# A change to a kernel

A Trainium2 kernel in raw Bass. Each change is traced through the code before it is run; then its result is given, and at the end why.

## The inputs

From the reference program:

~~~python
kernel_name = 'mk_sandwich_d1_jaxref_r8_d82a95'
~~~

The reference program's inputs, by name, type and shape:

~~~text
L0_attn_hidden_states: float32 [2, 1024, 128]
L0_attn_w_q: float32 [128, 128]
L0_attn_w_k: float32 [128, 128]
L0_attn_w_v: float32 [128, 128]
L0_attn_w_b: float32 [128, 4]
L0_attn_conv_q_w: float32 [128, 4]
L0_attn_conv_k_w: float32 [128, 4]
L0_attn_conv_v_w: float32 [128, 4]
L0_attn_fir1: float32 [128, 1]
L0_attn_fir3: float32 [128, 3]
L0_attn_fir7: float32 [128, 7]
L0_attn_fir15: float32 [128, 15]
L0_attn_fir31: float32 [128, 31]
L0_attn_gate_w1: float32 [156, 256]
L0_attn_gate_b1: float32 [256]
L0_attn_gate_w2: float32 [256, 28]
L0_attn_gate_b2: float32 [28]
L0_attn_norm_w: float32 [32]
L0_attn_w_o: float32 [128, 128]
L0_ffn_Wg: float32 [16, 128]
L0_ffn_W1: float32 [16, 128, 128]
L0_ffn_W2: float32 [16, 64, 128]
L0_ffn_Ws1: float32 [128, 256]
L0_ffn_Ws2: float32 [128, 128]
~~~

## The kernel

This version passes the check below. Parts that the changes do not touch are left out, as marked.

~~~python
import concourse.bass as bass
from concourse import mybir
from contextlib import ExitStack
import numpy as np
NB, SEQ, D = 2, 1024, 128
H, DH, C = 4, 32, 32
TILES = 4
TB = SEQ // TILES
TT = NB * TB
NCH = TB // C
G = NB * NCH
A = 4
Q = TB // A
FIRS = (31, 15, 7, 3)
MS = [(k + 3 + 3) // 4 for k in FIRS]
MX = MS[0]
NS = 7
STREAM = (4, 3, 2, 1, 0, 5, 6)
E, HE, HS = 16, 64, 128
PAIRS = E // 2
LN_EPS, L2_EPS, RMS_EPS, GATE_EPS = 1e-5, 1e-6, 1e-5, 0.02
LEVELS = 5
C_ID = 0
C_ONES = 128
C_I32 = 256
C_LOW = 288
C_UP = 320
C_LEV = 352
C_HEAD = 512
C_SEL = 512 + 1024
C_END = C_SEL + PAIRS * 128
# ... lines 32 to 48 left out
def build(nc, x_dram, w_q, w_k, w_v, w_b, conv_q, conv_k, conv_v, fir1, fir3, fir7, fir15, fir31,
          gate_w1, gate_b1, gate_w2, gate_b2, norm_w, w_o, Wg, W1, W2, Ws1, Ws2, consts, out):
    f32, bf16 = mybir.dt.float32, mybir.dt.bfloat16
    ALU, ACT, AX = mybir.AluOpType, mybir.ActivationFunctionType, mybir.AxisListType
    ctx = ExitStack()
    with ctx:
        def sb(name, shape, dt=f32):
            return ctx.enter_context(nc.sbuf_tensor(name, shape, dt))
        def sem(name):
            return ctx.enter_context(nc.semaphore(name))
# ... lines 59 to 75 left out
        firw = [sb(f"firw{s}", [128, H, 4 * MS[s]]) for s in range(4)]
        toep = [sb(f"toep{m}", [128, H, sum(m < x for x in MS), A, 32]) for m in range(MX)]
        fir1_row = sb("fir1_row", [128, 128])
        g1x = sb("g1x", [128, 2 * D])
# ... lines 80 to 87 left out
        sel = sb("sel", [48, PAIRS * 128])
        wo = sb("wo", [128, 128])
        wg_raw = sb("wg_raw", [E, 128])
        wgT = sb("wgT", [128, E])
        w1 = sb("w1", [128, PAIRS, 2, 2, HE])
        w2 = sb("w2", [128, PAIRS, 128])
        ws1 = sb("ws1", [128, 2 * HS])
        ws2 = sb("ws2", [128, 128])
        one = sb("one", [128, 1])
        x_all = sb("x_all", [128, TILES + 1, A, 128])
        st = sb("st", [128, A, 6])
        mv = sb("mv", [128, A, 2])
        rs = sb("rs", [128, 3, 2 * A * H])
        rnT = sb("rnT", [2 * A * H, 128])
        spare = sb("spare", [1, 1])
        xn = sb("xn", [128, A, 128])
        xnT = sb("xnT", [128, NB, 3 + TB])
        kqs = sb("kqs", [128, 2, TT])
        vF = sb("vF", [128, TT])
        vP = sb("vP", [128, TT])
        sq = sb("sq", [128, 2, TT])
        kq = sb("kq", [128, G, 2, C])
        beta = sb("beta", [128, TT])
        betaB = sb("betaB", [128, G, C])
        v4 = sb("v4", [128, H, 8 + Q, NB])
        vB = sb("vB", [128, G, C])
        Lc = sb("Lc", [128, G, C])
        LT = sb("LT", [128, G, C])
        X = sb("X", [128, G, C])
        XT = sb("XT", [128, G, C])
# ... lines 118 to 121 left out
        S = sb("S", [128, 2, NB, DH])
        r = sb("r", [128, NB, DH])
        u = sb("u", [128, NB, DH])
        oB = Lc
        oF = vP
        SM = sb("SM", [128, NS, A, H, DH])
# ... lines 128 to 138 left out
        ss = sb("ss", [128, A, H])
        oT = sb("oT", [128, TT])
        y1 = sb("y1", [128, A, 128])
        x1 = sb("x1", [128, A, 128])
        x2n = y1
        x2T = sb("x2T", [128, TT])
        rl = sb("rl", [128, A, E])
        top8 = sb("top8", [128, A, 8])
        want2 = sb("want2", [128, A, 8])
        rrep = sb("rrep", [128, A, E])
        re = sb("re", [128, A, E])
        rsum = sb("rsum", [128, A])
        cw = sb("cw", [128, A, E])
        cwr = sb("cwr", [128, 2, A, E])
        cw3 = sb("cw3", [128, A, 8, E], bf16)
        cwT = sb("cwT", [48, TT], bf16)
        zT = oT
        PS = ctx.enter_context(nc.psum_tensor("PS", [128, 8 * 512], f32))
        LEVEL_STEPS = 4 * (LEVELS - 1)
        def bank(i, n=1):
            return PS[:, 512 * i:512 * (i + n)]
        w_in = sem("w_in")
        w_late = sem("w_late")
        x0_in = sem("x0_in")
        x_in = sem("x_in")
        init = sem("init")
        wprep_pe = sem("wprep_pe")
        wprep = sem("wprep")
        toep_ready = sem("toep_ready")
        dve = sem("dve")
        poolc = sem("poolc")
        names = """xn_ready xnT_ps xnT_ready halo v_ps kq_ps beta_ps kq_silu sq_done silu_done vP_done beta_exp
             v4_halo v4_ready ssq_ps rn_ready rnT_ps rnT_ready rnF_ps kq_ready gram_ps x_ready m1_ps m1_ready
             m2_ps T_ready ks_ps r_ready u_ps u_ready ds_ps s_ready o_ps oF_ready fir_ps fir_out vt_ps vt_out
             dt_ps dt_out mix_in stat_ready statT_ps statT_ready hidx_ps hid_ps hid_ready logit_ps z_ready zabs z_exp
             z_ln mixed oT_ps oT_ready y_ps x2_ready x2T_ps x2T_ready router_ps re_in re_out cw_ready cwT_ps
# ... lines 175 to 198 left out
        W_IN, W_LATE = 16 * len(early), 16 * len(late)
        @block.gpsimd
        def _(eng):
            eng.memset(S[:, :, :, :], 0.0).then_inc(s["s_ready"], 1)
            eng.memset(xnT[:, :, :], 0.0).then_inc(init, 1)
            eng.memset(v4[:, :, :, :], 0.0).then_inc(init, 1)
            eng.memset(one[:, :], 1.0).then_inc(init, 1)
            eng.memset(cw3[:, :, :, :], 0.0).then_inc(init, 1)
            eng.memset(x_all[:, TILES, :, :], 0.0).then_inc(init, 1)
# ... lines 208 to 216 left out
            eng.wait_ge(w_in, W_IN)
            for m in range(MX):
                for i in range(4):
                    if m < MS[i]:
                        for a in range(A):
                            zp = 4 * MS[i] - 1 - 4 * m - a
                            t = eng.tensor_tensor(
                                out=toep[m][:, :, i, a, :],
                                in0=eye32.unsqueeze(1).to_broadcast([128, H, 32]),
                                in1=firw[i][:, :, zp:zp + 1].to_broadcast([128, H, 32]),
                                op=ALU.mult)
            t.then_inc(toep_ready, 1)
            eng.wait_ge(w_late, W_LATE)
            with eng.Fori(0, TILES) as k:
                eng.wait_ge(s["vt_out"], k + 1)
                eng.tensor_tensor(out=SM[:, 4, :, :, :], in0=SM[:, 6, :, :, :],
                                  in1=fir1_row[:, :].rearrange("p (h c) -> p h c", h=H).unsqueeze(1)
                                  .to_broadcast([128, A, H, DH]), op=ALU.mult).then_inc(s["mix_in"], 1)
        @block.sync
        def _(eng):
            with nc.allow_non_contiguous_dma("weights, once"):
                for dst, src in early:
                    eng.dma_start(dst, src).then_inc(w_in, 16)
                for dst, src in late:
                    eng.dma_start(dst, src).then_inc(w_late, 16)
            with eng.Fori(0, TILES) as k:
                eng.wait_ge(s["y_ready"], k + 1)
                for b in range(NB):
                    eng.dma_start(o_v[b, :, bass.ds(k, 1), :], x_all[b:128:2, bass.ds(k, 1), :, :].rearrange("p k a d -> p (k a) d")).then_inc(s["y_stored"], 16)
            eng.wait_ge(s["y_stored"], 32 * TILES)
        @block.scalar
        def _(eng):
            for t in range(TILES):
                for b in range(NB):
                    eng.dma_start(x_all[b:128:2, t, :, :],
                                  x_v[b, :, t, :]).then_inc(x_in if t else x0_in, 16)
            eng.wait_ge(init, 9)
            def tokens_to_features(k):
                if not isinstance(k, int):
                    eng.wait_ge(s["beta_ps"], k)
                    eng.wait_ge(s["hidx_ps"], k)
                eng.activation(xnT[:, :, 0:3], xnT[:, :, TB:TB + 3], ACT.Copy).then_inc(s["halo"], 1)
                eng.wait_ge(s["xnT_ps"], k + 1)
                eng.wait_ge(s["halo"], k + 1)
                eng.activation(xnT[:, :, 3:3 + TB].rearrange("p b (q a) -> p a q b", a=A),
                               bank(0).rearrange("p (a q b) -> p a q b", a=A, b=NB), ACT.Copy).then_inc(s["xnT_ready"], 1)
            def values(k):
                eng.wait_ge(s["v_ps"], k + 1)
                eng.activation(vF[:, :], bank(3), ACT.Silu).then_inc(s["silu_done"], 1)
                eng.activation(vP[:, :].rearrange("p (a q b) -> p b q a", a=A, b=NB),
                               bank(3).rearrange("p (b q a) -> p b q a", a=A, b=NB), ACT.Silu).then_inc(s["vP_done"], 1)
                eng.activation(v4[:, :, 0:8, :], v4[:, :, Q:Q + 8, :], ACT.Copy).then_inc(s["v4_halo"], 1)
                eng.wait_ge(s["silu_done"], k + 1)
                eng.wait_ge(s["v4_halo"], k + 1)
                for h in range(H):
                    for b in range(4):
                        t = eng.activation(v4[32 * b:32 * b + 32, h, 8:8 + Q, :],
                                           vF[32 * h:32 * h + 32, :].rearrange("p (n q a) -> p q n a", n=NB, a=4)[:, :, :, b],
                                           ACT.Copy)
                t.then_inc(s["v4_ready"], 1)
            def silus(k):
                for i in range(2):
                    eng.wait_ge(s["kq_ps"], 2 * k + i + 1)
                    eng.activation(kqs[:, i, :], bank(1 + i), ACT.Silu).then_inc(s["kq_silu"], 1)
                eng.wait_ge(s["kq_silu"], 2 * k + 2)
                eng.activation(sq[:, :, :], kqs[:, :, :], ACT.Square).then_inc(s["sq_done"], 1)
                eng.wait_ge(s["beta_ps"], k + 1)
                eng.activation(beta[:, :], bank(0), ACT.Tanh, scale=0.5).then_inc(s["beta_exp"], 1)
            def norms_back(k):
                eng.wait_ge(s["rnT_ps"], k + 1)
                eng.activation(rnT[:, :], bank(1)[0:2 * A * H, 128:256], ACT.Copy).then_inc(s["rnT_ready"], 1)
            def scan_u(k, n):
                eng.wait_ge(s["u_ps"], NCH * k + n + 1)
                eng.activation(u[:, :, :], bank(0)[:, 64:128].rearrange("p (b i) -> p b i", b=NB), ACT.Copy).then_inc(s["u_ready"], 1)
            def fir_out(k, h):
                if h == 0 and not isinstance(k, int):
                    eng.wait_ge(s["mixed"], k)
                eng.wait_ge(s["fir_ps"], 4 * k + h + 1)
                eng.activation(SM[:, 0:4, :, h, :],
                               bank((7, 3)[h % 2]).rearrange("p (s a c) -> p s a c", s=4, a=A),
                               ACT.Copy).then_inc(s["fir_out"], 1)
            def v_stream(k):
                eng.wait_ge(s["vt_ps"], k + 1)
                eng.activation(SM[:, 6, :, :, :].rearrange("p a h c -> p (a h c)"), bank(2), ACT.Copy).then_inc(s["vt_out"], 1)
            def delta_stream(k):
                eng.wait_ge(s["dt_ps"], k + 1)
                eng.activation(SM[:, 5, :, :, :].rearrange("p a h c -> p (a h c)"), bank(3), ACT.Copy).then_inc(s["dt_out"], 1)
            def gate_statistics(k):
                eng.wait_ge(s["statT_ps"], k + 1)
                eng.activation(statT.rearrange("s (b q a) -> s a q b", b=NB, a=A),
                               bank(7)[0:NS * H, :].rearrange("s (a q b) -> s a q b", a=A, b=NB),
                               ACT.Copy, scale=1.0 / DH).then_inc(s["statT_ready"], 1)
            def gate(k):
                for i in range(2):
                    eng.wait_ge(s["hid_ps"], 2 * k + i + 1)
                    eng.activation(hid[:, i, :].rearrange("p (a q b) -> p b q a", a=A, b=NB),
                                   bank(4 + i).rearrange("p (b q a) -> p b q a", a=A, b=NB), ACT.Gelu, bias=gb1[:, i:i + 1]).then_inc(s["hid_ready"], 1)
            def softplus(k):
                eng.wait_ge(s["z_ready"], k + 1)
                eng.activation(za[:, :, :], z[:, :, :], ACT.Abs).then_inc(s["zabs"], 1)
                eng.wait_ge(s["zabs"], k + 1)
                eng.activation(ze[:, :, :], za[:, :, :], ACT.Exp, scale=-1.0).then_inc(s["z_exp"], 1)
                eng.wait_ge(s["z_exp"], k + 1)
                eng.activation(zl[:, :, :], ze[:, :, :], ACT.Ln, bias=one[:, :]).then_inc(s["z_ln"], 1)
            def o_features(k):
                eng.wait_ge(s["oT_ps"], k + 1)
                eng.activation(oT[:, :], bank(6), ACT.Copy).then_inc(s["oT_ready"], 1)
            def x2_features(k):
                eng.wait_ge(s["x2T_ps"], k + 1)
                eng.activation(x2T[:, :], bank(6), ACT.Copy).then_inc(s["x2T_ready"], 1)
            def router_exp(k):
                eng.wait_ge(s["re_in"], k + 1)
                eng.activation(re[:, :, :], rrep[:, :, :], ACT.Exp).then_inc(s["re_out"], 1)
            def expert(k, j):
                n = (PAIRS + 1) * k + j
                eng.wait_ge(s["gate_ps"], n + 1)
                if j >= 2:
                    eng.wait_ge(s["h_ready"], n - 1)
                eng.activation(sg[:, j % 2, :], bank(5), ACT.Silu).then_inc(s["sg_ready"], 1)
            def z_features(k):
                eng.wait_ge(s["z_ps"], (PAIRS + 1) * (k + 1))
                eng.activation(zT[:, :], bank(7), ACT.Copy).then_inc(s["zT_ready"], 1)
            def tile(one_, two):
                if one_ is not None:
                    tokens_to_features(one_)
                if two is not None:
                    gate_statistics(two)
                    gate(two)
                    softplus(two)
                if one_ is not None:
                    values(one_)
                    silus(one_)
                    norms_back(one_)
                if two is not None:
                    o_features(two)
                if one_ is not None:
                    for h in range(3):
                        fir_out(one_, h)
                if two is not None:
                    x2_features(two)
                    expert(two, 0)
                    router_exp(two)
                if one_ is not None:
                    fir_out(one_, 3)
                    v_stream(one_)
                for n in range(NCH):
                    if one_ is not None:
                        scan_u(one_, n)
                    if two is not None:
                        expert(two, n + 1)
                if two is not None:
                    z_features(two)
                if one_ is not None:
                    delta_stream(one_)
            tile(0, None)
            eng.wait_ge(w_late, W_LATE)
# ... lines 373 to 376 left out
        def _(eng):
            cnt = [0]
            base = [0]
            def carry_wait():
                V.memset(spare[0:1, 0:1], 0.0)
            def link(ins):
                cnt[0] += 1
                ins.then_inc(dve, 1)
                eng.wait_ge(dve, base[0] + cnt[0])
            V = nc.vector
            def bc(ap, n=G):
                return ap.unsqueeze(1).to_broadcast([128, n, 32])
            def inv_sqrt(n):
                v, y, t = rs[:, 0, 0:n], rs[:, 1, 0:n], rs[:, 2, 0:n]
                i32 = mybir.dt.int32
                link(V.tensor_scalar(y.bitcast(i32), v.bitcast(i32), 1, None, ALU.logical_shift_right))
                link(V.tensor_scalar(y.bitcast(i32), y.bitcast(i32), -1.0, float(0x5F3759DF), ALU.mult, ALU.add))
                for _ in range(3):
                    link(V.tensor_tensor(t, y, y, ALU.mult))
                    link(V.scalar_tensor_tensor(out=t, in0=t, scalar=-0.5, in1=v, op0=ALU.mult, op1=ALU.mult))
                    link(V.scalar_tensor_tensor(out=y, in0=t, scalar=1.5, in1=y, op0=ALU.add, op1=ALU.mult))
            def moments(src):
                for a in range(A):
                    t = V.bn_stats(st[:, a, :], src(a))
                link(t)
                carry_wait()
                for a in range(A):
                    t = V.bn_aggr(mv[:, a, :], st[:, a, :])
                link(t)
                link(V.tensor_scalar(rs[:, 0, 0:A], mv[:, :, 1], LN_EPS, None, ALU.add))
            def scaled(src, dst):
                for a in range(A):
                    t = V.tensor_scalar(dst[:, a, :], src(a), mv[:, a, 0:1], rs[:, 1, a:a + 1],
                                        ALU.subtract, ALU.mult)
                return t
            def layer_norm(src, dst):
                moments(src)
                inv_sqrt(A)
                return scaled(src, dst)
# ... lines 416 to 419 left out
            for i in range(3):
                for t in range(4):
                    last = V.tensor_scalar(diag[:, i, t, :], ident, convw[:, i, t:t + 1], None, ALU.mult)
            last.then_inc(wprep, 1)
            eng.wait_ge(wprep_pe, 1)
            V.tensor_copy(wrawT[:, :, :], bank(0)[:, 0:384].rearrange("p (i n) -> p i n", i=3))
# ... lines 426 to 429 left out
            def late_weights():
                eng.wait_ge(w_late, W_LATE)
                V.tensor_copy(selb[:, :, :], sel[:, :].rearrange("e (t p) -> e t p", t=PAIRS))
                V.tensor_scalar(wo[:, :], wo_raw[:, :], normw[:, 0:1], None, ALU.mult)
                for i in range(NS):
                    V.tensor_copy(gb2[:, i, :], gb2raw[:, STREAM[i]::NS])
                for i in range(NS):
                    t = V.tensor_copy(g2[:, :, i, :], g2raw[:, :, STREAM[i]::NS])
                t.then_inc(wprep, 1)
            def feature_groups(ap):
                return ap.rearrange("p (g i) -> p g i", g=G)
            def norm_x(k, step):
                x = lambda a: x_all[:, bass.ds(k, 1), a, :].rearrange("p k d -> p (k d)")
                if step == 0:
                    moments(x)
                elif step == 1:
                    inv_sqrt(A)
                else:
                    scaled(x, xn).then_inc(s["xn_ready"], 1)
            def values_and_beta(k):
                eng.wait_ge(s["silu_done"], k + 1)
                V.transpose(vB[:, :, :], feature_groups(vF[:, :]))
                eng.wait_ge(s["beta_exp"], k + 1)
                link(V.tensor_scalar(beta[:, :], beta[:, :], 0.5, 0.5, ALU.mult, ALU.add))
                V.transpose(betaB[:, :, :], feature_groups(beta[:, :]))
            def inverse_norms(k):
                eng.wait_ge(s["ssq_ps"], k + 1)
                link(V.tensor_scalar(rs[:, 0, :], bank(1)[:, 0:2 * A * H], L2_EPS, None, ALU.add))
                inv_sqrt(2 * A * H)
                V.tensor_copy(rs[:, 2, :], rs[:, 1, :]).then_inc(s["rn_ready"], 1)
            def normalise(k):
                eng.wait_ge(s["rnF_ps"], k + 1)
                for i in range(2):
                    t = V.tensor_tensor(kq[:, :, i, :], feature_groups(kqs[:, i, :]), feature_groups(bank(1 + i)), ALU.mult)
                link(t)
                V.transpose(kB[:, :, :], kq[:, :, 0, :]).then_inc(s["kq_ready"], 1)
# ... lines 466 to 479 left out
            def level(k, i):
                l, f = 1 + i // 4, i % 2
                gs = slice(8 * f, 8 * f + 8)
                n = 8 * k + 2 * (l - 1) + f + 1
                if i % 4 < 2:
                    lev = cst[:, C_LEV + 32 * l:C_LEV + 32 * l + 32]
                    eng.wait_ge(s["m1_ps"], n)
                    V.tensor_tensor(M1[:, gs, :], bank(1 + f)[:, 0:256].rearrange("p (g i) -> p g i", g=8),
                                    bc(lev, 8), ALU.mult).then_inc(s["m1_ready"], 1)
                else:
                    eng.wait_ge(s["m2_ps"], n)
                    V.tensor_tensor(X[:, gs, :], X[:, gs, :], bank(1 + f)[:, 256:512].rearrange("p (g i) -> p g i", g=8),
                                    ALU.subtract).then_inc(s["x_ready"], 1)
                    eng.wait_ge(s["x_ready"], 10 * k + 2 * l + f + 1)
                    if l < LEVELS - 1:
                        V.transpose(XT[:, gs, :], X[:, gs, :])
                    else:
                        link(V.transpose(XT[:, gs, :], X[:, gs, :]))
                        V.tensor_tensor(XT[:, gs, :], XT[:, gs, :], betaB[:, gs, :], ALU.mult).then_inc(s["T_ready"], 1)
            def scan_r(k, n):
                eng.wait_ge(s["ks_ps"], NCH * k + n + 1)
                V.tensor_tensor(r[:, :, :], vB[:, :, :].rearrange("p (b n) i -> p b n i", b=NB)[:, :, n, :],
                                bank(0)[:, 0:64].rearrange("p (b i) -> p b i", b=NB), ALU.subtract).then_inc(s["r_ready"], 1)
            def scan_s(k, n):
                eng.wait_ge(s["ds_ps"], NCH * k + n + 1)
                V.tensor_tensor(S[:, (n + 1) % 2, :, :], S[:, n % 2, :, :],
                                bank(0)[:, 128:192].rearrange("p (b i) -> p b i", b=NB), ALU.add).then_inc(s["s_ready"], 1)
            def stats(i):
                return V.tensor_reduce(out=stat[:, :, i, :], in_=SM[:, i, :, :, :], op=ALU.add, axis=AX.X,
                                       apply_absolute_value=True)
            def delta_out(k):
                eng.wait_ge(s["o_ps"], k + 1)
                link(V.tensor_copy(oB[:, :, :], feature_groups(bank(3))))
                eng.wait_ge(s["vt_ps"], k + 1)
                V.transpose(oF[:, :].rearrange("p (a q b) -> p b q a", a=A, b=NB),
                            oB[:, :, :].rearrange("p g i -> p (g i)").rearrange("p (b q a) -> p b q a", b=NB, a=A)).then_inc(s["oF_ready"], 1)
            def statistics(k, n):
                if n == 0:
                    eng.wait_ge(s["fir_out"], H * (k + 1))
                if n < 4:
                    stats(n)
                elif n == 4:
                    eng.wait_ge(s["vt_out"], k + 1)
                    stats(6)
                elif n == 5:
                    eng.wait_ge(s["mix_in"], k + 1)
                    stats(4)
            def delta_statistics(k):
                eng.wait_ge(s["dt_out"], k + 1)
                stats(5).then_inc(s["stat_ready"], 1)
            def logits_out(k):
                eng.wait_ge(s["logit_ps"], k + 1)
                V.tensor_tensor(z[:, :, :], bank(7)[:, 0:A * NS * H].rearrange("p (a n) -> p a n", a=A),
                                gb2[:, :, :].rearrange("p s h -> p (s h)").unsqueeze(1).to_broadcast([128, A, NS * H]), ALU.add).then_inc(s["z_ready"], 1)
            def mix_weights(k):
                eng.wait_ge(s["z_ln"], k + 1)
                link(V.scalar_tensor_tensor(out=z[:, :, :], in0=z[:, :, :], scalar=0.0, in1=zl[:, :, :], op0=ALU.max, op1=ALU.add))
                zf = z[:, :, :].rearrange("p a (s h) -> p a s h", s=NS)
                link(V.tensor_scalar(z[:, :, :], z[:, :, :], GATE_EPS, None, ALU.add))
                link(V.tensor_reduce(out=wsum[:, :, :], in_=z[:, :, :].rearrange("p a (s h) -> p a h s", s=NS), op=ALU.add, axis=AX.X))
                link(V.reciprocal(wsum[:, :, :], wsum[:, :, :]))
                link(V.tensor_tensor(wt[:, :, :, :], zf, wsum[:, :, :].unsqueeze(2).to_broadcast([128, A, NS, H]), ALU.mult))
            def weigh(i, dst):
                return V.tensor_tensor(dst, SM[:, i, :, :, :],
                                       wt[:, :, i, :].unsqueeze(3).to_broadcast([128, A, H, DH]), ALU.mult)
            def mix_streams(first, last):
                for i in range(first, last):
                    if i == 0:
                        weigh(0, acc[:, 0, :, :, :])
                        link(weigh(1, prod[:, 1, :, :, :]))
                        continue
                    t = V.tensor_tensor(acc[:, i % 2, :, :, :], acc[:, (i - 1) % 2, :, :, :], prod[:, i % 2, :, :, :], ALU.add)
                    if i < NS - 1:
                        t = weigh(i + 1, prod[:, (i + 1) % 2, :, :, :])
                    link(t)
            def mix_norm(step):
                o = acc[:, (NS - 1) % 2, :, :, :]
                pr = prod[:, 0, :, :, :]
                if step == 0:
                    link(V.tensor_tensor(pr, o, o, ALU.mult))
                    link(V.tensor_reduce(out=ss[:, :, :], in_=pr, op=ALU.add, axis=AX.X))
                    link(V.tensor_scalar(rs[:, 0, 0:A * H], ss[:, :, :].rearrange("p a h -> p (a h)"), 1.0 / DH, RMS_EPS, ALU.mult, ALU.add))
                else:
                    inv_sqrt(A * H)
                    V.tensor_tensor(pr, o, rs[:, 1, 0:A * H].rearrange("p (a h) -> p a h", a=A).unsqueeze(3).to_broadcast([128, A, H, DH]), ALU.mult).then_inc(s["mixed"], 1)
            def residual(k, step):
                y = lambda a: bank(4)[:, 128 * a:128 * a + 128]
                x = lambda a: x1[:, a, :]
                if step == 0:
                    eng.wait_ge(s["y_ps"], k + 1)
                    moments(y)
                elif step == 1 or step == 4:
                    inv_sqrt(A)
                elif step == 2:
                    link(scaled(y, y1))
                    link(V.tensor_tensor(x1[:, :, :], y1[:, :, :], x_all[:, bass.ds(k, 1), :, :].rearrange("p k a d -> p (k a) d"), ALU.add))
                elif step == 3:
                    moments(x)
                else:
                    scaled(x, x2n).then_inc(s["x2_ready"], 1)
            def router(k):
                eng.wait_ge(s["router_ps"], k + 1)
                link(V.tensor_copy(rl[:, :, :], bank(6)[:, 0:A * E].rearrange("p (a e) -> p a e", a=A)))
                carry_wait()
                for a in range(A):
                    t = V.max(top8[:, a, :], rl[:, a, :])
                link(t)
                V.tensor_tensor(rrep[:, :, :], rl[:, :, :], top8[:, :, 0:1].to_broadcast([128, A, E]), ALU.subtract).then_inc(s["re_in"], 1)
                V.tensor_copy(want2[:, :, 0:2], top8[:, :, 0:2])
                link(V.memset(want2[:, :, 2:8], 3.0e38))
                carry_wait()
                for a in range(A):
                    t = V.match_replace(out=cwr[:, 0, a, :], in_to_replace=want2[:, a, :], in_values=rl[:, a, :], imm_value=-3.0e38)
                link(t)
                link(V.tensor_tensor(cwr[:, 1, :, :], rl[:, :, :], cwr[:, 0, :, :], ALU.is_gt))
            def router_shares(k):
                eng.wait_ge(s["re_out"], k + 1)
                link(V.tensor_reduce(out=rsum[:, :], in_=re[:, :, :], op=ALU.add, axis=AX.X))
                link(V.reciprocal(rsum[:, :], rsum[:, :]))
                link(V.tensor_tensor(cw[:, :, :], re[:, :, :], cwr[:, 1, :, :], ALU.mult))
                link(V.tensor_tensor(cw[:, :, :], cw[:, :, :], rsum[:, :].unsqueeze(2).to_broadcast([128, A, E]), ALU.mult))
                link(V.tensor_copy(cw3[:, :, 0, :], cw[:, :, :]))
                link(V.tensor_tensor(cwr[:, 0, :, :], cw[:, :, :], cw3[:, :, 0, :], ALU.subtract))
                link(V.tensor_copy(cw3[:, :, 1, :], cwr[:, 0, :, :]))
                link(V.tensor_tensor(cwr[:, 1, :, :], cwr[:, 0, :, :], cw3[:, :, 1, :], ALU.subtract))
                V.tensor_copy(cw3[:, :, 2, :], cwr[:, 1, :, :]).then_inc(s["cw_ready"], 1)
            def router_rows(k):
                eng.wait_ge(s["cwT_ps"], k + 1)
                V.tensor_copy(cwT[:, :], bank(6)[0:48, 0:256].bitcast(bf16)).then_inc(s["cwT_ready"], 1)
            def weigh_expert(k, j):
                eng.wait_ge(s["sg_ready"], (PAIRS + 1) * k + j + 1)
                if j > 0:
                    eng.wait_ge(s["wts_ps"], PAIRS * k + j)
                    V.tensor_tensor(sc[:, j % 2, :], sg[:, j % 2, :], bank(6), ALU.mult).then_inc(s["sc_ready"], 1)
            def expert_hidden(k, j):
                n = (PAIRS + 1) * k + j
                if j > 0:
                    eng.wait_ge(s["sc_ready"], PAIRS * k + j)
                eng.wait_ge(s["up_ps"], n + 1)
                a_ = sc if j > 0 else sg
                if j >= 2:
                    carry_wait()
                    eng.wait_ge(s["z_ps"], n - 1)
                V.tensor_tensor(hT[:, j % 2, :], a_[:, j % 2, :], bank(4), ALU.mult).then_inc(s["h_ready"], 1)
            def result(k):
                eng.wait_ge(s["yo_ps"], k + 1)
                link(layer_norm(lambda a: bank(6)[:, 128 * a:128 * a + 128], y1))
                V.tensor_tensor(x_all[:, bass.ds(k, 1), :, :].rearrange("p k a d -> p (k a) d"), y1[:, :, :], x1[:, :, :], ALU.add).then_inc(s["y_ready"], 1)
            def between_levels(k, i):
                if 2 <= i < 8:
                    residual(k, i - 2)
                elif i == 10:
                    router(k)
                elif i == 11:
                    weigh_expert(k, 0)
                    expert_hidden(k, 0)
                elif i == 12:
                    router_shares(k)
                elif i == 14:
                    router_rows(k)
            def next_norm(k, n):
                if n == 2 and isinstance(k, int):
                    eng.wait_ge(x_in, 32 * (TILES - 1))
                if n in (2, 4, 6):
                    norm_x(k + 1, n // 2 - 1)
            def tile(at, one_, two):
# ... lines 646 to 661 left out
                if one_ is not None:
                    gram_out(one_)
                for i in range(LEVEL_STEPS):
                    if one_ is not None:
                        level(one_, i)
# ... lines 667 to 696 left out
        def _(eng):
            T = nc.tensor
            eng.wait_ge(w_in, W_IN)
            eng.wait_ge(init, 9)
            def mm(o, lhsT, rhs, start=True, stop=True):
                return T.matmul(o, lhsT, rhs, start=start, stop=stop)
            for i in range(3):
# ... lines 704 to 706 left out
            for i in range(3):
                mm(bank(1 + i), wrawT[:, i, :], diag[:, i, :, :].rearrange("p t n -> p (t n)")).then_inc(wprep_pe, 1)
            eng.wait_ge(wprep, 5)
            def carry_wait():
                T.matmul(bank(0)[:, 448:480], identb[:, :], identb[:, 0:32], start=True, stop=True)
            def mm4(o, lhsT, rhs, start=True, stop=True):
                for h in range(H):
                    q = slice(32 * h, 32 * h + 32)
                    t = T.matmul(o[q, :], lhsT[q, :], rhs[q, :], start=start, stop=stop, tile_position=(32 * h, 32 * h))
                return t
            def transposes(n, src, cols=128):
                for a in range(A):
                    t = T.transpose(bank(n)[0:cols, 128 * a:128 * a + 128], src(a), ident)
                return t
            def flat(ap):
                return ap.rearrange("p h c -> p (h c)")
            def x_transposes(k):
                eng.wait_ge(s["xn_ready"], k + 1)
                transposes(0, lambda a: xn[:, a, :]).then_inc(s["xnT_ps"], 1)
            def projection(k, n, i):
                for tap in range(4):
                    t = mm(bank(n), wtap[:, i, tap, :], xnT[:, :, tap:tap + TB], start=tap == 0, stop=tap == 3)
                t.then_inc(s["v_ps" if i == 2 else "kq_ps"], 1)
            def projection_v(k):
                eng.wait_ge(s["xnT_ready"], k + 1)
                if not isinstance(k, int):
                    eng.wait_ge(s["vt_out"], k)
                    eng.wait_ge(s["dt_out"], k)
                projection(k, 3, 2)
            def projection_kq(k):
                projection(k, 1, 1)
                projection(k, 2, 0)
                mm(bank(0), flat(wb_rep[:, :, :]), xnT[:, :, 3:3 + TB]).then_inc(s["beta_ps"], 1)
            def square_sums(k):
                eng.wait_ge(s["sq_done"], k + 1)
                for i in range(2):
                    for a in range(A):
                        c = H * (A * i + a)
                        t = mm(bank(1)[:, c:c + H], sq[:, i, 128 * a:128 * a + 128], cst[:, C_ONES:C_ONES + 128:DH])
                t.then_inc(s["ssq_ps"], 1)
            def norm_rows(k):
                eng.wait_ge(s["rn_ready"], k + 1)
                T.transpose(bank(1)[0:2 * A * H, 128:256], rs[:, 2, :], ident).then_inc(s["rnT_ps"], 1)
                eng.wait_ge(s["vP_done"], k + 1)
                eng.wait_ge(s["rnT_ready"], k + 1)
                for i in range(2):
                    for a in range(A):
                        t = mm(bank(1 + i)[:, 128 * a:128 * a + 128], headsel[:, A * i + a, :], rnT[:, :])
                t.then_inc(s["rnF_ps"], 1)
            def grams(k):
                eng.wait_ge(s["kq_ready"], k + 1)
                carry_wait()
                for g in range(G):
                    t = mm4(PS[:, 512 + 64 * g:512 + 64 * g + 64], kq[:, g, 0, :], kq[:, g, :, :].rearrange("p w i -> p (w i)"))
                t.then_inc(s["gram_ps"], 1)
            def level(k, i):
                l, f = 1 + i // 4, i % 2
                if i % 4 < 2:
                    eng.wait_ge(s["x_ready"], 10 * k + 2 * (l - 1) + f + 1)
                    lhsT, rhs, at, done = LT, X, 0, "m1_ps"
                else:
                    eng.wait_ge(s["m1_ready"], 8 * k + 2 * (l - 1) + f + 1)
                    lhsT, rhs, at, done = XT, M1, 256, "m2_ps"
                carry_wait()
                for g in range(8):
                    t = mm4(bank(1 + f)[:, at + 32 * g:at + 32 * g + 32], lhsT[:, 8 * f + g, :], rhs[:, 8 * f + g, :])
                t.then_inc(s[done], 1)
            def fir_step(k, h, m):
                if m == 0 and h == 0:
                    eng.wait_ge(s["v4_ready"], k + 1)
                    if isinstance(k, int):
                        eng.wait_ge(toep_ready, 1)
                    else:
                        eng.wait_ge(s["z_ready"], k)
                if m == 0 and h >= 2:
                    eng.wait_ge(s["fir_out"], H * k + h - 1)
                w = 128 * sum(m < x for x in MS)
                t = mm(bank((7, 3)[h % 2])[:, 0:w], v4[:, h, 8 - m:8 - m + Q, :].rearrange("p q b -> p (q b)"),
                       toep[m][:, h, :, :, :].rearrange("p s a c -> p (s a c)"), start=m == 0, stop=m == MX - 1)
                if m == MX - 1:
                    t.then_inc(s["fir_ps"], 1)
            def fir(k, h):
                for m in range(MX):
                    fir_step(k, h, m)
            def fir_fill(k, i):
                for j in range(2 * MX * i // LEVEL_STEPS, 2 * MX * (i + 1) // LEVEL_STEPS):
                    fir_step(k, 2 + j // MX, j % MX)
            def scan(k, n, filler):
                sn = NCH * k + n
                eng.wait_ge(s["s_ready"], sn + 1)
                gs = [(b, b * NCH + n) for b in range(NB)]
                carry_wait()
                for b, g in gs:
                    t = mm4(bank(0)[:, 32 * b:32 * b + 32], kq[:, g, 0, :], S[:, n % 2, b, :])
                t.then_inc(s["ks_ps"], 1)
                filler(0)
                eng.wait_ge(s["r_ready"], sn + 1)
                carry_wait()
                for b, g in gs:
                    t = mm4(bank(0)[:, 64 + 32 * b:96 + 32 * b], XT[:, g, :], r[:, b, :])
                t.then_inc(s["u_ps"], 1)
                filler(1)
                eng.wait_ge(s["u_ready"], sn + 1)
                carry_wait()
                for b, g in gs:
                    t = mm4(bank(0)[:, 128 + 32 * b:160 + 32 * b], kB[:, g, :], u[:, b, :])
                t.then_inc(s["ds_ps"], 1)
                for b, g in gs:
                    mm4(bank(3)[:, 32 * g:32 * g + 32], kq[:, g, 1, :], S[:, n % 2, b, :], stop=False)
                    t = mm4(bank(3)[:, 32 * g:32 * g + 32], attnT[:, g, :], u[:, b, :], start=False)
                if n == NCH - 1:
                    t.then_inc(s["o_ps"], 1)
                filler(2)
            def v_tokens(k):
                transposes(2, lambda a: vP[:, 128 * a:128 * a + 128]).then_inc(s["vt_ps"], 1)
            def delta_tokens(k):
                eng.wait_ge(s["oF_ready"], k + 1)
                transposes(3, lambda a: oF[:, 128 * a:128 * a + 128]).then_inc(s["dt_ps"], 1)
            def hidden_tokens(k):
                for i in range(2):
                    t = mm(bank(4 + i), g1x[:, 128 * i:128 * i + 128], xnT[:, :, 3:3 + TB], stop=False)
                t.then_inc(s["hidx_ps"], 1)
            def hidden_statistics(k):
                eng.wait_ge(s["stat_ready"], k + 1)
                T.matmul(bank(7)[:, 0:32], ident, ident[:, 0:32], start=True, stop=True)
                transposes(7, lambda a: stat[:, a, :, :].rearrange("p s h -> p (s h)"), cols=NS * H).then_inc(s["statT_ps"], 1)
                eng.wait_ge(s["statT_ready"], k + 1)
                for i in range(2):
                    mm(bank(4 + i), g1s[:, 128 * i:128 * i + 128], statT, start=False).then_inc(s["hid_ps"], 1)
            def logits(k):
                eng.wait_ge(s["hid_ready"], 2 * k + 2)
                for a in range(A):
                    for i in range(2):
                        t = mm(bank(7)[:, 28 * a:28 * a + 28], hid[:, i, 128 * a:128 * a + 128],
                               g2[:, i, :, :].rearrange("p s h -> p (s h)"), start=i == 0, stop=i == 1)
                t.then_inc(s["logit_ps"], 1)
            def mixed_transposes(k):
                eng.wait_ge(s["mixed"], k + 1)
                transposes(6, lambda a: flat(prod[:, 0, a, :, :])).then_inc(s["oT_ps"], 1)
            def output_projection(k):
                eng.wait_ge(s["oT_ready"], k + 1)
                for a in range(A):
                    t = mm(bank(4)[:, 128 * a:128 * a + 128], oT[:, 128 * a:128 * a + 128], wo[:, :])
                t.then_inc(s["y_ps"], 1)
            def x2_transposes(k):
                eng.wait_ge(s["x2_ready"], k + 1)
                transposes(6, lambda a: x2n[:, a, :]).then_inc(s["x2T_ps"], 1)
            def router(k):
                eng.wait_ge(s["x2T_ready"], k + 1)
                for a in range(A):
                    t = mm(bank(6)[:, E * a:E * a + E], x2T[:, 128 * a:128 * a + 128], wgT[:, :])
                t.then_inc(s["router_ps"], 1)
            def router_weights(k):
                eng.wait_ge(s["cw_ready"], k + 1)
                for a in range(A):
                    t = T.transpose(bank(6)[:, 0:256].bitcast(bf16)[:, 128 * a:128 * a + 128],
                                    cw3[:, a, :, :].rearrange("p c e -> p (c e)"), identb[:, :])
                t.then_inc(s["cwT_ps"], 1)
            def expert_gate(k, j):
                if j > 0:
                    eng.wait_ge(s["sg_ready"], (PAIRS + 1) * k + j)
                mm(bank(5), flat(w1[:, j - 1, 1, :, :]) if j else ws1[:, HS:2 * HS], x2T[:, :]).then_inc(s["gate_ps"], 1)
            def expert_weights(k, j):
                if j == 1:
                    eng.wait_ge(s["cwT_ready"], k + 1)
                else:
                    eng.wait_ge(s["sc_ready"], PAIRS * k + j - 1)
                mm(bank(6), selb[:, j - 1, :], cwT[:, :]).then_inc(s["wts_ps"], 1)
            def expert_up(k, j):
                if j > 0:
                    eng.wait_ge(s["h_ready"], (PAIRS + 1) * k + j)
                mm(bank(4), flat(w1[:, j - 1, 0, :, :]) if j else ws1[:, 0:HS], x2T[:, :]).then_inc(s["up_ps"], 1)
            def expert_down(k, j):
                eng.wait_ge(s["h_ready"], (PAIRS + 1) * k + j + 1)
                mm(bank(7), w2[:, j - 1, :] if j else ws2[:, :], hT[:, j % 2, :],
                   start=j == 0, stop=j == PAIRS).then_inc(s["z_ps"], 1)
            def expert_tokens(k):
                eng.wait_ge(s["zT_ready"], k + 1)
                transposes(6, lambda a: zT[:, 128 * a:128 * a + 128]).then_inc(s["yo_ps"], 1)
            def tile(one_, two):
                if two is not None:
                    hidden_tokens(two)
                if one_ is not None:
                    x_transposes(one_)
                if two is not None:
                    hidden_statistics(two)
                if one_ is not None:
                    projection_v(one_)
                if two is not None:
                    logits(two)
                if one_ is not None:
                    projection_kq(one_)
                    square_sums(one_)
                    fir(one_, 0)
                    norm_rows(one_)
                    fir(one_, 1)
                    grams(one_)
                if two is not None:
                    mixed_transposes(two)
                for i in range(LEVEL_STEPS):
                    if one_ is not None:
                        level(one_, i)
                        fir_fill(one_, i)
                    if two is not None:
                        if i == 0:
                            output_projection(two)
                        elif i == 7:
                            x2_transposes(two)
                        elif i == 8:
                            router(two)
                        elif i == 10:
                            expert_gate(two, 0)
                            expert_up(two, 0)
                        elif i == 12:
                            router_weights(two)
                if one_ is not None:
                    eng.wait_ge(s["T_ready"], 2 * one_ + 2)
                    eng.wait_ge(s["fir_out"], H * one_ + H)
                    v_tokens(one_)
                def filler(i):
                    if two is not None and i == 0:
                        expert_weights(two, n + 1)
                        expert_gate(two, n + 1)
                    elif two is not None and i == 1:
                        expert_up(two, n + 1)
                    elif two is not None:
                        expert_down(two, n)
                for n in range(NCH):
                    if one_ is not None:
                        scan(one_, n, filler)
                    else:
                        for i in range(3):
                            filler(i)
# ... lines 940 to 951 left out
LOOP_STEPS = 119
_INS = ["hidden_states", "w_q", "w_k", "w_v", "w_b", "conv_q_w", "conv_k_w", "conv_v_w", "fir1", "fir3", "fir7",
        "fir15", "fir31", "gate_w1", "gate_b1", "gate_w2", "gate_b2", "norm_w", "w_o"]
_FFN = ["Wg", "W1", "W2", "Ws1", "Ws2"]
def kernel(**inputs):
# ... lines 957 to 965 left out
    for name, a in arrays.items():
        args.append(nc.dram_tensor(name, a.shape, _mybir.dt.from_np(a.dtype), kind="ExternalInput").ap())
    out = nc.dram_tensor("out", (NB, SEQ, D), _mybir.dt.float32, kind="ExternalOutput").ap()
# ... lines 969 to 972 left out
~~~

## The check

Each version is built for the chip and then run in the instruction-level simulator with its race detector on. The run must end, and the outputs must be finite and agree with the reference within bounds. A version can fail by a data race, a semaphore race, a deadlock, NaN or inf, wrong values, a read of memory that it has not written, or a refusal by the build. The simulator fills memory that was never written with NaN and refuses most reads of bytes that still belong to an earlier tile. The race detector takes semaphore waits and drains, with what follows from them, as order. Queue order serves between TensorE's matmuls and transposes, except in the row-tile case below; on another engine it does not order a compute instruction's write after an earlier compute instruction's read, whatever the distance. It also counts as data races, when nothing orders them, two engines on one PSUM bank and 32-partition quadrant, reads included; two matmuls from different row tiles of one tiling mode into one bank and quadrant; and two Pool instructions in which different Q7 cores both read or both write the same 16 partitions, the cores being counted from each operand's start partition. A wait on an engine's compute instruction covers its earlier compute instructions. Most reads of SBUF or PSUM bytes last written under another tensor's name are refused, padding included.

## Change 1, to the kernel above

~~~diff
--- before.py
+++ after.py
@@ -100,6 +100,7 @@
         rs = sb("rs", [128, 3, 2 * A * H])
         rnT = sb("rnT", [2 * A * H, 128])
         spare = sb("spare", [1, 1])
+        pspare = sb("pspare", [128, 2])
         xn = sb("xn", [128, A, 128])
         xnT = sb("xnT", [128, NB, 3 + TB])
         kqs = sb("kqs", [128, 2, TT])
@@ -154,6 +155,7 @@
         cwT = sb("cwT", [48, TT], bf16)
         zT = oT
         PS = ctx.enter_context(nc.psum_tensor("PS", [128, 8 * 512], f32))
+        FIR_BANKS = (7, 3, 5, 4)
         LEVEL_STEPS = 4 * (LEVELS - 1)
         def bank(i, n=1):
             return PS[:, 512 * i:512 * (i + n)]
@@ -228,6 +230,16 @@
             t.then_inc(toep_ready, 1)
             eng.wait_ge(w_late, W_LATE)
             with eng.Fori(0, TILES) as k:
+                eng.tensor_copy(v4[:, :, 0:8, :], v4[:, :, Q:Q + 8, :]).then_inc(s["v4_halo"], 1)
+                eng.wait_ge(s["silu_done"], k + 1)
+                eng.tensor_tensor(out=pspare[:, 0:1], in0=one[:, :], in1=one[:, :], op=ALU.mult)
+                eng.wait_ge(s["v4_halo"], k + 1)
+                eng.tensor_tensor(out=pspare[:, 1:2], in0=one[:, :], in1=one[:, :], op=ALU.mult)
+                for h in range(H):
+                    for b in range(4):
+                        t = eng.tensor_copy(v4[32 * b:32 * b + 32, h, 8:8 + Q, :],
+                                            vF[32 * h:32 * h + 32, :].rearrange("p (n q a) -> p q n a", n=NB, a=4)[:, :, :, b])
+                t.then_inc(s["v4_ready"], 1)
                 eng.wait_ge(s["vt_out"], k + 1)
                 eng.tensor_tensor(out=SM[:, 4, :, :, :], in0=SM[:, 6, :, :, :],
                                   in1=fir1_row[:, :].rearrange("p (h c) -> p h c", h=H).unsqueeze(1)
@@ -265,15 +277,6 @@
                 eng.activation(vF[:, :], bank(3), ACT.Silu).then_inc(s["silu_done"], 1)
                 eng.activation(vP[:, :].rearrange("p (a q b) -> p b q a", a=A, b=NB),
                                bank(3).rearrange("p (b q a) -> p b q a", a=A, b=NB), ACT.Silu).then_inc(s["vP_done"], 1)
-                eng.activation(v4[:, :, 0:8, :], v4[:, :, Q:Q + 8, :], ACT.Copy).then_inc(s["v4_halo"], 1)
-                eng.wait_ge(s["silu_done"], k + 1)
-                eng.wait_ge(s["v4_halo"], k + 1)
-                for h in range(H):
-                    for b in range(4):
-                        t = eng.activation(v4[32 * b:32 * b + 32, h, 8:8 + Q, :],
-                                           vF[32 * h:32 * h + 32, :].rearrange("p (n q a) -> p q n a", n=NB, a=4)[:, :, :, b],
-                                           ACT.Copy)
-                t.then_inc(s["v4_ready"], 1)
             def silus(k):
                 for i in range(2):
                     eng.wait_ge(s["kq_ps"], 2 * k + i + 1)
@@ -293,7 +296,7 @@
                     eng.wait_ge(s["mixed"], k)
                 eng.wait_ge(s["fir_ps"], 4 * k + h + 1)
                 eng.activation(SM[:, 0:4, :, h, :],
-                               bank((7, 3)[h % 2]).rearrange("p (s a c) -> p s a c", s=4, a=A),
+                               bank(FIR_BANKS[h]).rearrange("p (s a c) -> p s a c", s=4, a=A),
                                ACT.Copy).then_inc(s["fir_out"], 1)
             def v_stream(k):
                 eng.wait_ge(s["vt_ps"], k + 1)
@@ -350,14 +353,13 @@
                 if two is not None:
                     o_features(two)
                 if one_ is not None:
-                    for h in range(3):
+                    for h in range(H):
                         fir_out(one_, h)
                 if two is not None:
                     x2_features(two)
                     expert(two, 0)
                     router_exp(two)
                 if one_ is not None:
-                    fir_out(one_, 3)
                     v_stream(one_)
                 for n in range(NCH):
                     if one_ is not None:
@@ -563,7 +565,7 @@
                     inv_sqrt(A * H)
                     V.tensor_tensor(pr, o, rs[:, 1, 0:A * H].rearrange("p (a h) -> p a h", a=A).unsqueeze(3).to_broadcast([128, A, H, DH]), ALU.mult).then_inc(s["mixed"], 1)
             def residual(k, step):
-                y = lambda a: bank(4)[:, 128 * a:128 * a + 128]
+                y = lambda a: bank(6)[:, 128 * a:128 * a + 128]
                 x = lambda a: x1[:, a, :]
                 if step == 0:
                     eng.wait_ge(s["y_ps"], k + 1)
@@ -723,17 +725,19 @@
             def x_transposes(k):
                 eng.wait_ge(s["xn_ready"], k + 1)
                 transposes(0, lambda a: xn[:, a, :]).then_inc(s["xnT_ps"], 1)
-            def projection(k, n, i):
-                for tap in range(4):
+            def projection(k, n, i, taps=range(4)):
+                for tap in taps:
                     t = mm(bank(n), wtap[:, i, tap, :], xnT[:, :, tap:tap + TB], start=tap == 0, stop=tap == 3)
-                t.then_inc(s["v_ps" if i == 2 else "kq_ps"], 1)
+                if tap == 3:
+                    t.then_inc(s["v_ps" if i == 2 else "kq_ps"], 1)
             def projection_v(k):
                 eng.wait_ge(s["xnT_ready"], k + 1)
                 if not isinstance(k, int):
                     eng.wait_ge(s["vt_out"], k)
                     eng.wait_ge(s["dt_out"], k)
-                projection(k, 3, 2)
-            def projection_kq(k):
+                projection(k, 3, 2, range(0, 1))
+            def projection_vkq(k):
+                projection(k, 3, 2, range(1, 4))
                 projection(k, 1, 1)
                 projection(k, 2, 0)
                 mm(bank(0), flat(wb_rep[:, :, :]), xnT[:, :, 3:3 + TB]).then_inc(s["beta_ps"], 1)
@@ -778,19 +782,14 @@
                         eng.wait_ge(toep_ready, 1)
                     else:
                         eng.wait_ge(s["z_ready"], k)
-                if m == 0 and h >= 2:
-                    eng.wait_ge(s["fir_out"], H * k + h - 1)
                 w = 128 * sum(m < x for x in MS)
-                t = mm(bank((7, 3)[h % 2])[:, 0:w], v4[:, h, 8 - m:8 - m + Q, :].rearrange("p q b -> p (q b)"),
+                t = mm(bank(FIR_BANKS[h])[:, 0:w], v4[:, h, 8 - m:8 - m + Q, :].rearrange("p q b -> p (q b)"),
                        toep[m][:, h, :, :, :].rearrange("p s a c -> p (s a c)"), start=m == 0, stop=m == MX - 1)
                 if m == MX - 1:
                     t.then_inc(s["fir_ps"], 1)
             def fir(k, h):
                 for m in range(MX):
                     fir_step(k, h, m)
-            def fir_fill(k, i):
-                for j in range(2 * MX * i // LEVEL_STEPS, 2 * MX * (i + 1) // LEVEL_STEPS):
-                    fir_step(k, 2 + j // MX, j % MX)
             def scan(k, n, filler):
                 sn = NCH * k + n
                 eng.wait_ge(s["s_ready"], sn + 1)
@@ -846,7 +845,7 @@
             def output_projection(k):
                 eng.wait_ge(s["oT_ready"], k + 1)
                 for a in range(A):
-                    t = mm(bank(4)[:, 128 * a:128 * a + 128], oT[:, 128 * a:128 * a + 128], wo[:, :])
+                    t = mm(bank(6)[:, 128 * a:128 * a + 128], oT[:, 128 * a:128 * a + 128], wo[:, :])
                 t.then_inc(s["y_ps"], 1)
             def x2_transposes(k):
                 eng.wait_ge(s["x2_ready"], k + 1)
@@ -895,18 +894,19 @@
                 if two is not None:
                     logits(two)
                 if one_ is not None:
-                    projection_kq(one_)
+                    projection_vkq(one_)
                     square_sums(one_)
                     fir(one_, 0)
                     norm_rows(one_)
                     fir(one_, 1)
                     grams(one_)
+                    fir(one_, 2)
+                    fir(one_, 3)
                 if two is not None:
                     mixed_transposes(two)
                 for i in range(LEVEL_STEPS):
                     if one_ is not None:
                         level(one_, i)
-                        fir_fill(one_, i)
                     if two is not None:
                         if i == 0:
                             output_projection(two)
@@ -915,6 +915,8 @@
                         elif i == 8:
                             router(two)
                         elif i == 10:
+                            if one_ is not None:
+                                eng.wait_ge(s["fir_out"], H * one_ + H)
                             expert_gate(two, 0)
                             expert_up(two, 0)
                         elif i == 12:
~~~

### Trace

1. Hunks in order.
- `pspare` [128, 2] is added in SBUF.
- `FIR_BANKS = (7, 3, 5, 4)` gives one PSUM bank per head.
- The Pool loop gains the halo copy of `v4` (`v4_halo`), waits on `silu_done` and `v4_halo`, two `pspare` multiplies, and sixteen copies `vF` to `v4` (`v4_ready`).
- The same block leaves ScalarE's `values`, with its two waits.
- `fir_out` reads `bank(FIR_BANKS[h])`.
- ScalarE runs `fir_out` for h = 0..3 together.
- `residual` reads bank 6, not 4.
- `projection` takes `taps`; tap 0 of v stays in `projection_v`, taps 1..3 go to `projection_vkq` (bank 3, `v_ps`).
- `fir_step` loses the `fir_out` wait, uses `FIR_BANKS`; `fir_fill` is removed.
- `output_projection` writes bank 6.
- TensorE's `tile` calls `fir(one_, 2)` and `fir(one_, 3)` after `grams`, and waits on `fir_out` at i == 10.

2. Are the new operands legal and written? All Pool operands are SBUF fp32. The partition starts are 0, 32, 64 and 96. `v4` and `one` are written by Pool memsets that increment `init`. `pspare` is written only. No printed Pool line waits on `init`, but lines 208 to 216 are left out. Pool does wait for `w_late` only, a DMA semaphore. The first halo copy therefore reads `v4[:, :, 64:72, :]` after the memset with no printed wait on it, and the matter rests on unseen lines.

3. The sixteen Pool copies, run by hand with Q = 256 / 4 = 64.
- h=0, b=0 reads `vF[0:32]` and writes `v4[0:32, 0, 8:72, :]`.
- h=0, b=1 reads `vF[0:32]` and writes `v4[32:64, 0, ...]`.
- h=1, b=0 reads `vF[32:64]` and writes `v4[0:32, 1, ...]`.
- h=3, b=3 reads `vF[96:128]` and writes `v4[96:128, 3, ...]`.

No wait stands between any two of them, and only the last carries `then_inc`.

4. Do different Q7 cores meet on the same 16 partitions? The check counts cores from each operand's start partition. In each 32-partition copy, core 0 takes the operand's first 16 partitions and core 1 the next 16. Within the sixteen copies, partitions 32..47 are always core 0's as a write target (b=1), and as a read source (h=1). The copies agree among themselves on reads against reads and on writes against writes.

5. The neighbours with 128 partitions count differently: there, partitions 32..47 belong to core 2. The halo copy reads and writes all of `v4`'s partitions, and `eng.wait_ge(s["v4_halo"], k + 1)` covers it. After that wait comes `eng.tensor_tensor(out=pspare[:, 1:2], in0=one[:, :], in1=one[:, :], op=ALU.mult)`. It has no increment, and no wait follows it.
- It writes partitions 32..47 through core 2. The second copy (h=0, b=1) writes partitions 32..47 through core 0.
- It reads partitions 32..47 of `one` through core 2. The fifth copy (h=1) reads partitions 32..47 through core 0.

The Trainium skill, GPSIMD Engine Reference, states that consecutive Pool instructions are no barrier between cores: each core begins the next instruction when its own share is done. The pair is unordered on every schedule at k = 0, and it fits the stated rule word for word. The rule speaks of partitions, not bytes; if it needed shared bytes, this pair would fall away, as `pspare` and `v4` are distinct.

6. After the copies comes `eng.wait_ge(s["vt_out"], k + 1)`. `vt_out` follows `vt_ps`, from `v_tokens`, which TensorE issues after `fir_step` waited `v4_ready` >= k + 1. The `SM[:, 4]` multiply is ordered after all sixteen copies.

7. Is the halo copy of trip k+1 ordered? It has no wait in front. It reads columns 64..72, written by trip k's copies, and writes columns 0..8, read by the FIR matmuls of tile k. Pool has passed `vt_out` >= k + 1, and `v_tokens` stood behind `fir_out` >= 4k + 4; both hazards are covered. Its neighbour, the `mix_in` multiply, also spans 128 partitions, so the cores match. For k = 3, `v4_halo` reaches 4 and `silu_done` 4.

8. Which orders went with the removed ScalarE waits? `vF` is rewritten by `values(k+1)` after `v_ps`, which TensorE increments after its `v4_ready` wait of tile k, so Pool's reads are done. `wait_ge(silu_done)` also left ScalarE, and `silus` touches neither `vF` nor `vP`. `norm_rows` still waits on `vP_done`.

9. Bank 3. Tap 0 has `start=True`, then `logits(two)` writes bank 7 only, then taps 1..3 accumulate. `v_ps` still gets one increment a tile. `fir(one_, 1)` writes bank 3 after `norm_rows` waited `vP_done`, which covers both Silu reads. The later `scan` writes come after the `fir_out` wait before `v_tokens`.

10. Banks 5 and 4 for heads 2 and 3. `gate(two)` reads both, and `logits` waited `hid_ready` >= 2k + 2 earlier on TensorE. In `tile(0, None)` no reader of 4 or 5 comes earlier in the printed lines. Bank 5 is next written by `expert_gate(two, 0)` and bank 4 by `expert_up(two, 0)`, behind `fir_out` >= 4·one_ + 4: 8 for one_ = 1, 16 for one_ = 3. The next `hidden_tokens` follows the same count before `v_tokens`.

11. Bank 6. `output_projection` waits `oT_ready`, which ends ScalarE's read. `residual` reads it in steps 0 and 2, each under `link`, and `x2_transposes` waits `x2_ready` from step 5. The order holds.

12. Can the new placement deadlock? ScalarE's `o_features(two)` needs `oT_ps`, now behind `fir(one_, 3)`. Those matmuls wait for nothing beyond `v4_ready`, `toep_ready` and `z_ready`. `fir_out(one_, 0)` waits `mixed`, already needed for `oT_ps`. The i == 10 wait is met by ScalarE work placed before `x2_features`. Pool's `silu_done` wait needs `v_ps`, now after `logits`, which needs `gate(two)`, earlier on ScalarE. No cycle appears in the printed lines. VectorE's `tile`, `gram_out` and `kernel` are partly left out and are not judged.

13. The banks, counts and cross-engine orders close. What stays open is on Pool: the 128-partition `pspare[:, 1:2]` multiply followed with no wait by 32-partition copies at offsets 32, 64 and 96. It is met in the first trip on every schedule, ahead of any result. The order of step 2 cannot be settled and would be of the same kind. The forecast is a data race between Q7 cores, first at the copy into `v4[32:64, 0, 8:72, :]`.

Verdict before the run: it fails with a data race (chance of passing: 27 in 100).

### Result

The version failed with a data race.

~~~text
RaceCondition: Serialization hazard (Pool instruction with Q7 core 2 writing SBUF partitions 32-47 then Pool instruction with Q7 core 0 writing SBUF partitions 32-47): the earlier instruction is Pool instruction #110 and engine Pool is only synchronized with Pool instructions through #108 when the current instruction issues; two Q7 cores both reading, or both writing, the same 16 SBUF partitions at the same time can corrupt data and hang the Pool engine (seen on trn2 hardware). Make the Pool engine wait for the earlier instruction's completion before it issues the current one.
Earlier instruction:
I-169 :  PL TensorTensor wait:S[v4_halo]>=R[Pool_tmp_164] out=[dt.float32@pspare_set+1:[[2, 128], [1, 1]]] in=[dt.float32@one_set:[[1, 128], [1, 1]], dt.float32@one_set:[[1, 128], [1, 1]]] op=AluOpType.mult 
Current instruction:
I-171 :  PL TensorCopy out=[dt.float32@v4_set+18448:[[576, 32], [1, 128]]] in=[dt.float32@vF_set+1:[[512, 32], [4, 64], [256, 2]]] 
~~~

## Trying a fix

Step 5 found this: instruction #110 is the `pspare[:, 1:2]` multiply, core 2 on partitions 32-47; the current copy writes `v4[32:64, 0, 8:72, :]` with core 0. The `v4_halo` wait reaches only #108. The `pspare[:, 0:1]` multiply is equally exposed, so both go.

~~~diff
--- before.py
+++ after.py
@@ -101,5 +101,4 @@
         rnT = sb("rnT", [2 * A * H, 128])
         spare = sb("spare", [1, 1])
-        pspare = sb("pspare", [128, 2])
         xn = sb("xn", [128, A, 128])
         xnT = sb("xnT", [128, NB, 3 + TB])
@@ -233,7 +232,5 @@
                 eng.tensor_copy(v4[:, :, 0:8, :], v4[:, :, Q:Q + 8, :]).then_inc(s["v4_halo"], 1)
                 eng.wait_ge(s["silu_done"], k + 1)
-                eng.tensor_tensor(out=pspare[:, 0:1], in0=one[:, :], in1=one[:, :], op=ALU.mult)
                 eng.wait_ge(s["v4_halo"], k + 1)
-                eng.tensor_tensor(out=pspare[:, 1:2], in0=one[:, :], in1=one[:, :], op=ALU.mult)
                 for h in range(H):
                     for b in range(4):
~~~

The `v4_halo` wait now stands directly before the sixteen copies and covers the halo copy and every earlier Pool instruction, the last trip's `mix_in` multiply included. The copies agree on cores among themselves, and `vt_out` orders the next 128-partition instruction after them. No count changes. The remaining risk is a second fault hidden behind the first, in the moved banks or in left-out VectorE lines; the traced orders make that less likely. Chance of passing: 83 in 100.

The patched version passed the check.

The run confirms that the sixteen copies can stay on Pool once both `pspare` multiplies are gone; it was a simulator run, since the patched version was not run on a chip. That cures the fault, because no 128-partition Pool instruction now stands between the halo copy, whose increment the `v4_halo` wait counts, and the sixteen copies. Only the two fillers and their tensor are given up. No run tested the removal of `pspare[:, 0:1]` alone.

## Why change 1 failed

The rule comes from the check's message: two Q7 cores that both write, or both read, the same 16 partitions need a completion wait or an explicit drain between their instructions, even where the tensors differ. The message reports corruption and hangs seen on trn2. Before the change the copies ran on ScalarE, where no Q7 cores are involved, and no filler stood beside them.

The trace in hindsight. Step 5 decided it, and step 13 named the right copy. The doubt "if it needed shared bytes" is settled: `pspare` and `v4` are different tensors and the check still objects.

Step 2 is false in "Pool does wait for `w_late` only": Pool also runs `eng.wait_ge(w_in, W_IN)`. Its doubt about the memset of `v4` and the first halo copy is settled by the patched version, which keeps that pair and passes; a wait in lines 208 to 216 likely orders it. Step 13's "would be of the same kind" is false as to the Q7 cores: both instructions span 128 partitions, so the same core takes the same partitions in each, and a missing order there would be an ordinary data race on `v4`. Steps 9, 10, 11 and 12, on the banks and the absence of a deadlock, agree with the pass, which also covers the left-out VectorE lines.

To carry over. When work moves to Pool, compare the Pool instructions that have no completion wait or explicit drain between them and whose operands start at different partitions: if different Q7 cores, counted from each operand's start, both read or both write the same 16 partitions, a completion wait or an explicit drain must stand between the two instructions, even for different tensors. Filler instructions added to carry a wait count too.
